# A change to a kernel

A Trainium2 kernel in raw Bass. Each change is traced through the code before it is run; then its result is given, and at the end why.

## The inputs

From the reference program:

~~~python
kernel_name = 'mk_adaln_ffn_d1_seqx_r8_0ed05b'
~~~

The reference program's inputs, by name, type and shape:

~~~text
x: float32 [2, 512, 128]
cond_512: float32 [2, 64]
L0_cond_down_project: float32 [128, 32]
L0_cond_down_gamma: float32 [64, 32]
L0_cond_down_beta: float32 [64, 32]
L0_cond_up_project: float32 [32, 128]
L0_cond_up_gamma: float32 [64, 128]
L0_cond_up_beta: float32 [64, 128]
L0_ffn_gate_W: float32 [8, 128]
L0_ffn_w1_e: float32 [8, 128, 512]
L0_ffn_w3_e: float32 [8, 128, 512]
L0_ffn_w2_e: float32 [8, 512, 128]
L0_ffn_w1_s: float32 [8, 128, 64]
L0_ffn_w3_s: float32 [8, 128, 64]
L0_ffn_w2_s: float32 [8, 64, 128]
~~~

## The kernel

This version passes the check below. Parts that the changes do not touch are left out, as marked.

~~~python
from contextlib import ExitStack
import concourse.bass as bass
from concourse import mybir
F32 = mybir.dt.float32
F32R = mybir.dt.float32r
BF16 = mybir.dt.bfloat16
I32 = mybir.dt.int32
U32 = mybir.dt.uint32
ALU = mybir.AluOpType
ACT = mybir.ActivationFunctionType
AX = mybir.AxisListType.X
P = 128
TOPK = 2
RING = 4
AHEAD = 3
RAW = 3
def build(nc, x_cols, params, w13, w2, out, B):
    D, T = x_cols.shape
    S = T // B
    TT = T // P
    TB = S // P
    E = w13.shape[1] - 1
    F = w13.shape[2] // 2
    FC = F // P
    H = 32
    C = 64
    SHARED = E
    UNITS = B * FC
    NT = TOPK * TT + E - 1
    NTP = NT + NT % 2
    PAIRS = TOPK * TT
    ALPHA = 0.5
    GATE_SHARED = ALPHA / E
    MODS = 2 * H + 2 * D
    AT_MODS, AT_COND, AT_DOWN, AT_UP = 0, MODS, MODS + B, MODS + B + H
    AT_GATE = AT_UP + D
    assert D == P and S == F == 512 and UNITS == 8 and NT == 23 and AT_GATE + E == params.shape[1]
    with ExitStack() as ctx:
        def sb(name, shape, dt=F32):
            return ctx.enter_context(nc.sbuf_tensor(name, shape, dt))
        def psum(name, shape, dt=F32):
            return ctx.enter_context(nc.psum_tensor(name, shape, dt))
        def sem(name):
            return ctx.enter_context(nc.semaphore(name))
        x2_rows = nc.dram_tensor("x2_rows", [T, 2 * D], F32R, kind="Internal").ap()
        sum_b = nc.dram_tensor("sum_b", [T + P, D], F32, kind="Internal").ap()
        sums = [out, sum_b]
        raw = sb("raw", [P, RAW, 3 * F])
        w13_hi = sb("w13_hi", [P, E + 1, 2 * F], F32R)
        w13_lo = sb("w13_lo", [P, E + 1, 2 * F], F32R)
        w2_parts = sb("w2_parts", [P, E + 1, FC, 2, D], F32R)
        pr = sb("pr", [P, params.shape[1]])
        xT = sb("xT", [P, T])
        cond_wide = sb("cond_wide", [C, B, P])
        w_down = sb("w_down", [P, B, H])
        w_up = sb("w_up", [H, B, D])
        small = sb("small", [P, T])
        inner = small[0:H]
        yT = small[:, 0:S]
        x2T = sb("x2T", [P, T])
        x2h = sb("x2h", [P, T], F32R)
        x2l = sb("x2l", [P, T], F32R)
        x2_parts = sb("x2_parts", [P, TT, 2, D], F32R)
        ident = sb("ident", [P, P])
        ident_r = sb("ident_r", [P, P], F32R)
        zeros = sb("zeros", [P, D])
        warm = sb("warm", [P, 512], BF16)
        desc = sb("desc", [P, E])
        thresholds = sb("thresholds", [P, TT])
        tile_iota = sb("tile_iota", [P, NTP])
        slot_iota = sb("slot_iota", [P, P])
        token_iota = sb("token_iota", [P, TT])
        dump_row = sb("dump_row", [P, 1])
        before = sb("before", [P, P], BF16)
# ... lines 75 to 80 left out
        chosen = sb("chosen", [P, TOPK, TT, E])
        sel = sb("sel", [P, TT, E], BF16)
        exps = sb("exps", [P, TT, E])
        exp_second = sb("exp_second", [P, TT])
        total = sb("total", [P, TT])
        gates = sb("gates", [P, TOPK, TT])
        filled = sb("filled", [P, E, TT])
        base = sb("base", [P, 4, 4 + E])
        place = sb("place", [P, TT, E])
        place_of = sb("place_of", [P, TOPK, TT, E])
        pos_f = sb("pos_f", [P, PAIRS])
        pos = sb("pos", [P, PAIRS], I32)
        in_tile = sb("in_tile", [P, PAIRS], I32)
        tile_at = sb("tile_at", [P, PAIRS], I32)
        hot_slot = sb("hot_slot", [P, PAIRS, P], F32R)
        hot_tile = sb("hot_tile", [P, PAIRS, NTP])
        payload = sb("payload", [P, PAIRS, 3], F32R)
        spread = sb("spread", [P, PAIRS, 3, NTP], F32R)
# ... lines 99 to 113 left out
        y = small[:, S + 2 * D:S + 4 * D].rearrange("p (s d) -> p s d", s=2)
        shared_rows = x2T[:].rearrange("p (j d) -> p j d", d=D)
        gu = psum("gu", [P, 4, 512])
        hT = psum("hT", [P, 2, 512])
        px = psum("px", [P, 512])
        py = psum("py", [P, 512])
        params_in, x_in = sem("params_in"), sem("x_in")
        raw_in = [sem(f"raw_in{r}") for r in range(RAW)]
        consts, consts_step, warm_ready = sem("consts"), sem("consts_step"), sem("warm_ready")
        hi_done = sem("hi_done")
        lo_vector, lo_pool = sem("lo_vector"), sem("lo_pool")
        cond_ready, mods_done, scaled = sem("cond_ready"), sem("mods_done"), sem("scaled")
        down_ready, up_ready = sem("down_ready"), sem("up_ready")
        inner_done, relu_done, adapted = sem("inner_done"), sem("relu_done"), sem("adapted")
        x2_done, x2h_done, x2l_done = sem("x2_done"), sem("x2h_done"), sem("x2l_done")
        rows_turned, rows_done, x2_stored = sem("rows_turned"), sem("rows_done"), sem("x2_stored")
        step_done = sem("step_done")
        logits_done, below_done, second_done, exps_done = (
            sem("logits_done"), sem("below_done"), sem("second_done"), sem("exps_done"))
        sel_done, places_done, hot_done, dispatched = (
            sem("sel_done"), sem("places_done"), sem("hot_done"), sem("dispatched"))
        src_ready, dst_ready, experts_ready = sem("src_ready"), sem("dst_ready"), sem("experts_ready")
        g_done, u_done, silu_done, h_done = sem("g_done"), sem("u_done"), sem("silu_done"), sem("h_done")
        hh_done, hl_done = sem("hh_done"), sem("hl_done")
        unit_added = sem("unit_added")
        yT_copied, y_turned, shared_done = sem("yT_copied"), sem("y_turned"), sem("shared_done")
        gathered = [sem(f"gathered{r}") for r in range(RING)]
        scattered = [sem(f"scattered{s}") for s in range(2)]
# ... lines 142 to 145 left out
        def expert_at(n):
            return SHARED if n == 0 else n - 1
        def lo_count(n):
            if n in LO_ON_POOL:
                return lo_pool, 2 * (LO_ON_POOL.index(n) + 1)
            return lo_vector, 2 * sum(m not in LO_ON_POOL for m in range(n + 1))
        def w2_raw(r):
            return raw[:, r, 2 * F:3 * F].rearrange("p (c d) -> p c d", c=FC)
        def tile_loop(eng, first, last, step):
            rounds = (last - first + 1) // RING
            with eng.Fori(0, rounds) as i:
                for k in range(RING):
                    step(RING * i + (first + k), i + (first + k) // RING, (first + k) % RING)
            for t in range(first + RING * rounds, last + 1):
                step(t, t // RING, t % RING)
        @block.sync
        def _(sp):
            sp.dma_start(pr[:], params).then_inc(params_in, 16)
            sp.dma_start(xT[:], x_cols).then_inc(x_in, 16)
            for n in range(E + 1):
                e, r = expert_at(n), n % RAW
                if n >= RAW:
                    split_by, count = lo_count(n - RAW)
                    sp.wait_ge(split_by, count)
                sp.dma_start(raw[:, r, 0:2 * F], w13[:, e]).then_inc(raw_in[r], 16)
                sp.dma_start(raw[:, r, 2 * F:3 * F], w2[:, e]).then_inc(raw_in[r], 16)
                if n == 2:
                    sp.wait_ge(consts, 1)
                    sp.dma_start(out[T:T + P], zeros[:]).then_inc(zeros_set, 16)
                    sp.dma_start(sum_b.rearrange("(a p) d -> p a d", p=P),
                                 zeros[:].unsqueeze(1).to_broadcast([P, TT + 1, D])).then_inc(zeros_set, 16)
                if n in (STORE_AFTER, STORE_AFTER + 1):
                    b = n - STORE_AFTER
                    sp.wait_ge(rows_done, b + 1)
                    sp.dma_start(x2_rows.rearrange("(j p) d -> p j d", p=P)[:, TB * b:TB * b + TB].bitcast(F32),
                                 x2_parts[:, TB * b:TB * b + TB].rearrange("p j k d -> p j (k d)").bitcast(F32)
                                 ).then_inc(x2_stored, 16)
            for b in range(B):
                sp.wait_ge(shared_done, b + 1)
                sp.dma_start(out[S * b:S * b + S].rearrange("(j p) d -> p j d", p=P),
                             shared_rows[:, TB * b:TB * b + TB]).then_inc(sums_set, 16)
            sp.wait_ge(sums_set, 16 * B)
            sp.wait_ge(zeros_set, 16 * 2)
            sp.wait_ge(x2_stored, 16 * B)
        @block.gpsimd
        def _(pool):
            nc.gpsimd.memset(warm[:], 0.0).then_inc(warm_ready, 1)
            nc.gpsimd.memset(ident[:], 0.0).then_inc(consts_step, 1)
            nc.gpsimd.memset(before[:], 0.0).then_inc(consts_step, 1)
            nc.gpsimd.memset(ones[:], 1.0).then_inc(consts_step, 1)
            pool.wait_ge(consts_step, 3)
            nc.gpsimd.affine_select(out=ident[:], in_=ident[:], compare_op=ALU.not_equal, fill=1.0,
                                    base=0, pattern=[[-1, P]], channel_multiplier=1).then_inc(consts_step, 1)
            nc.gpsimd.affine_select(out=before[:], in_=before[:], compare_op=ALU.is_ge, fill=1.0,
                                    base=0, pattern=[[-1, P]], channel_multiplier=1).then_inc(consts_step, 1)
            pool.wait_ge(consts_step, 5)
            nc.gpsimd.tensor_copy(ident_r[:], ident[:]).then_inc(consts_step, 1)
            for ap, pattern, start, per_partition in (
                (desc[:], [[-1, E]], E, 0),
                (thresholds[:], [[P, TT]], 0, 0),
                (tile_iota[:], [[1, NTP]], 0, 0),
                (slot_iota[:], [[1, P]], 0, 0),
                (token_iota[:], [[P, TT]], 1, 1),
                (dump_row[:], [[0, 1]], T + 1, 1),
            ):
                nc.gpsimd.iota(ap, pattern=pattern, base=start, channel_multiplier=per_partition,
                               allow_small_or_imprecise_dtypes=True).then_inc(consts_step, 1)
            nc.gpsimd.memset(zeros[:], 0.0).then_inc(consts_step, 1)
            pool.wait_ge(consts_step, 13)
            nc.gpsimd.memset(thresholds[:, 0:1], -1.0).then_inc(consts, 1)
            def weights_lo(n, part):
                e, r = expert_at(n), n % RAW
                pool.wait_ge(hi_done, n + 1)
                if part == 0:
                    nc.gpsimd.tensor_tensor(w13_lo[:, e], raw[:, r, 0:2 * F], w13_hi[:, e].bitcast(F32),
                                            ALU.subtract).then_inc(lo_pool, 1)
                else:
                    nc.gpsimd.tensor_tensor(w2_parts[:, e, :, 1], w2_raw(r), w2_parts[:, e, :, 0].bitcast(F32),
                                            ALU.subtract).then_inc(lo_pool, 1)
            def unit_lo(u):
                pool.wait_ge(hh_done, u + 1)
                nc.gpsimd.tensor_tensor(hl[:, u % 2], h[:, u % 2], hh[:, u % 2].bitcast(F32),
                                        ALU.subtract).then_inc(hl_done, 1)
            for n in LO_ON_POOL:
                weights_lo(n, 0)
# ... lines 231 to 233 left out
            def gather(t):
                if t >= RING:
                    pool.wait_ge(xT_done, t - RING + 1)
                nc.gpsimd.indirect_dma_start(
                    out=xg[:, t % RING], out_offset=None, in_=x2_rows,
                    in_offset=bass.IndirectOffsetOnAxis(ap=src_idx[:, t:t + 1], axis=0),
                ).then_inc(gathered[t % RING], 16)
            def scatter_add(t):
                pool.wait_ge(y_out, t + 1)
                if t >= 2:
                    pool.wait_ge(scattered[t % 2], 16 * (t // 2))
                nc.gpsimd.indirect_dma_start(
                    out=sums[t % 2], out_offset=bass.IndirectOffsetOnAxis(ap=dst_idx[:, t:t + 1], axis=0),
                    in_=y[:, t % 2], in_offset=None, compute_op=ALU.add,
                ).then_inc(scattered[t % 2], 16)
            pool.wait_ge(x2_stored, 16 * B)
            pool.wait_ge(src_ready, 1)
            for t in range(RING):
                gather(t)
                if FIRST_GATHERS + t < UNITS:
                    unit_lo(FIRST_GATHERS + t)
            for u in range(FIRST_GATHERS + RING, UNITS):
                unit_lo(u)
            pool.wait_ge(dst_ready, 1)
            pool.wait_ge(zeros_set, 16 * 2)
            pool.wait_ge(sums_set, 16 * B)
            for t in range(RING, RING + AHEAD):
                gather(t)
            for t in range(NT):
                if t + RING + AHEAD < NT:
                    gather(t + RING + AHEAD)
                scatter_add(t)
            pool.wait_ge(scattered[0], 16 * ((NT + 1) // 2))
            pool.wait_ge(scattered[1], 16 * (NT // 2))
            pool.dma_start(out[0:T], sum_b[0:T], accum_op=ALU.add,
                           max_dma_last_dim=8192).then_inc(merged, 16)
            pool.wait_ge(merged, 16)
        @block.scalar
        def _(act):
            def weights_hi(n):
                e, r = expert_at(n), n % RAW
                act.wait_ge(raw_in[r], 32 * (n // RAW + 1))
                nc.scalar.activation(w13_hi[:, e], raw[:, r, 0:2 * F], ACT.Copy)
                nc.scalar.activation(w2_parts[:, e, :, 0], w2_raw(r), ACT.Copy).then_inc(hi_done, 1)
            def silu_g(n, s):
                act.wait_ge(g_done, n + 1)
                nc.scalar.activation(silu[:, s], gu[:, s], ACT.Silu).then_inc(silu_done, 1)
            def rows_out(b):
                act.wait_ge(rows_turned, b + 1)
                nc.scalar.activation(x2_parts[:, TB * b:TB * b + TB].rearrange("p j k d -> p (j k d)"),
                                     hT[:].rearrange("p k c -> p (k c)"), ACT.Copy).then_inc(rows_done, 1)
            def unit_hi(u):
                act.wait_ge(h_done, u + 1)
                if u >= 2:
                    act.wait_ge(unit_added, u - 1)
                nc.scalar.activation(hh[:, u % 2], h[:, u % 2], ACT.Copy).then_inc(hh_done, 1)
            def shared_out(b):
                act.wait_ge(y_turned, b + 1)
                nc.scalar.activation(shared_rows[:, TB * b:TB * b + TB].rearrange("p j d -> p (j d)"), py[:],
                                     ACT.Copy).then_inc(shared_done, 1)
            weights_hi(0)
            weights_hi(1)
            for b in range(B):
                act.wait_ge(inner_done, b + 1)
                nc.scalar.activation(inner[:, S * b:S * b + S], gu[0:H, 2 + b], ACT.Relu).then_inc(relu_done, 1)
            for b in range(B):
                act.wait_ge(x2_done, b + 1)
                nc.scalar.activation(x2h[:, S * b:S * b + S], x2T[:, S * b:S * b + S], ACT.Copy).then_inc(x2h_done, 1)
            weights_hi(2)
            rows_out(0)
            act.wait_ge(second_done, 1)
            nc.scalar.activation(exps[:], below[:, 0], ACT.Exp).then_inc(exps_done, 1)
            nc.scalar.activation(exp_second[:], top[:, 1], ACT.Exp).then_inc(exps_done, 1)
            silu_g(0, 0)
            rows_out(1)
            for u in range(1, UNITS):
                silu_g(u, u % 2)
                unit_hi(u - 1)
                if u in (1, 3, 4):
                    weights_hi((3, 0, 4, 5)[u - 1])
                if u == FC + 2:
                    shared_out(0)
            def split_x(t, s):
                act.wait_ge(xT_done, t + 1)
                nc.scalar.activation(xs[:, s].rearrange("p k q -> p (k q)"), px[:, 0:2 * P],
                                     ACT.Copy).then_inc(xs_done, 1)
            def split_h(t, s):
                act.wait_ge(hT_done, t + 1)
                nc.scalar.activation(hh[:, s], hT[:, s], ACT.Copy).then_inc(hh_done, 1)
            def y_first(t, s):
                act.wait_ge(y_done, t + 1)
                nc.scalar.activation(y_main[:, s], py[:, 0:D], ACT.Copy).then_inc(y_main_done, 1)
            unit_hi(UNITS - 1)
            split_x(0, 0)
            def step(t, turn, r):
                s = r % 2
                silu_g(UNITS + t, s)
                split_x(t + 1, 1 - s)
                if not isinstance(t, int) or t >= 1:
                    split_h(t - 1, 1 - s)
                if not isinstance(t, int) or t >= 2:
                    y_first(t - 2, s)
# ... lines 336 to 346 left out
            y_first(NT - 2, (NT - 2) % 2)
            y_first(NT - 1, (NT - 1) % 2)
        @block.vector
        def _(dve):
            tt, ts, stt = nc.vector.tensor_tensor, nc.vector.tensor_scalar, nc.vector.scalar_tensor_tensor
            reduce = nc.vector.tensor_reduce
            steps = [0]
            def step_on(ins, wait=True):
                steps[0] += 1
                ins.then_inc(step_done, 1)
                if wait:
                    dve.wait_ge(step_done, steps[0])
            def wide(a):
                return a.unsqueeze(2).to_broadcast([P, TT, E])
            def weights_lo(n):
                e, r = expert_at(n), n % RAW
                dve.wait_ge(hi_done, n + 1)
                tt(w13_lo[:, e], raw[:, r, 0:2 * F], w13_hi[:, e].bitcast(F32), ALU.subtract).then_inc(lo_vector, 1)
                tt(w2_parts[:, e, :, 1], w2_raw(r), w2_parts[:, e, :, 0].bitcast(F32),
                   ALU.subtract).then_inc(lo_vector, 1)
            def unit_mix(u):
                dve.wait_ge(u_done, u + 1)
                dve.wait_ge(silu_done, u + 1)
                if u >= 2:
                    dve.wait_ge(hl_done, u - 1)
                stt(h[:, u % 2], silu[:, u % 2], GATE_SHARED, gu[:, 2 + u % 2], ALU.mult, ALU.mult).then_inc(h_done, 1)
            def yT_out(b):
                dve.wait_ge(unit_added, FC * (b + 1))
                if b:
                    dve.wait_ge(y_turned, b)
                tt(yT, hT[:, 0], xT[:, S * b:S * b + S], ALU.add).then_inc(yT_copied, 1)
            dve.wait_ge(params_in, 16)
            nc.vector.tensor_copy(cond_wide[:], pr[0:C, AT_COND:AT_COND + B].unsqueeze(2).to_broadcast([C, B, P])
                                  ).then_inc(cond_ready, 1)
            dve.wait_ge(mods_done, 1)
            tt(w_down[:], gu[:, 0:2, 0:H], pr[:, AT_DOWN:AT_DOWN + H].unsqueeze(1).to_broadcast([P, B, H]),
               ALU.mult).then_inc(scaled, 1)
            tt(w_up[:], gu[0:H, 0:2, 2 * H:2 * H + D], pr[0:H, AT_UP:AT_UP + D].unsqueeze(1).to_broadcast([H, B, D]),
               ALU.mult).then_inc(scaled, 1)
            dve.wait_ge(scaled, 1)
            tt(w_down[:], w_down[:], gu[:, 0:2, H:2 * H], ALU.add).then_inc(down_ready, 1)
            dve.wait_ge(scaled, 2)
            tt(w_up[:], w_up[:], gu[0:H, 0:2, 2 * H + D:2 * H + 2 * D], ALU.add).then_inc(up_ready, 1)
            step_on(nc.vector.memset(base[:], 0.0), wait=False)
            weights_lo(1)
            dve.wait_ge(x_in, 16)
            for b in range(B):
                dve.wait_ge(adapted, b + 1)
                tt(x2T[:, S * b:S * b + S], hT[:, b], xT[:, S * b:S * b + S], ALU.add).then_inc(x2_done, 1)
            for b in range(B):
                dve.wait_ge(x2h_done, b + 1)
                tt(x2l[:, S * b:S * b + S], x2T[:, S * b:S * b + S], x2h[:, S * b:S * b + S].bitcast(F32),
                   ALU.subtract).then_inc(x2l_done, 1)
            dve.wait_ge(consts, 1)
            desc_w = desc[:].unsqueeze(1).to_broadcast([P, TT, E])
            def pick(k, logits, signal):
                step_on(reduce(top[:, k], logits, AX, ALU.max))
                tt(below[:, k], logits, wide(top[:, k]), ALU.subtract).then_inc(signal, 1)
                dve.wait_ge(signal, 1)
                step_on(stt(cand[:], below[:, k], 0.0, desc_w, ALU.is_equal, ALU.mult))
                step_on(reduce(best[:], cand[:], AX, ALU.max))
                step_on(tt(chosen[:, k], cand[:], wide(best[:]), ALU.is_equal))
            dve.wait_ge(logits_done, 1)
            pick(0, px[:, 0:TT * E].rearrange("p (j e) -> p j e", e=E), below_done)
            step_on(stt(left[:], chosen[:, 0], -1e30, below[:, 0], ALU.mult, ALU.add))
            pick(1, left[:], second_done)
            tt(sel[:], chosen[:, 0], chosen[:, 1], ALU.add).then_inc(sel_done, 1)
            unit_mix(0)
            dve.wait_ge(exps_done, 1)
            step_on(reduce(total[:], exps[:], AX, ALU.add))
            step_on(nc.vector.reciprocal(gates[:, 0], total[:]))
            dve.wait_ge(exps_done, 2)
            step_on(tt(gates[:, 1], gates[:, 0], exp_second[:], ALU.mult))
            step_on(ts(gates[:], gates[:], 1.0 - ALPHA, None, ALU.mult))
            dve.wait_ge(places_done, 1)
            step_on(tt(filled[:], px[:, TT * E:TT * E + E].unsqueeze(2).to_broadcast([P, E, TT]),
                       thresholds[:].unsqueeze(1).to_broadcast([P, E, TT]), ALU.is_gt))
            step_on(reduce(base[:, 0, 4:], filled[:], AX, ALU.add))
            for k, by in enumerate((1, 2, 4)):
                step_on(tt(base[:, k + 1, 4:], base[:, k, 4:], base[:, k, 4 - by:4 - by + E], ALU.add))
            unit_mix(1)
            step_on(stt(place[:], base[:, 3, 3:3 + E].unsqueeze(1).to_broadcast([P, TT, E]), float(P),
                        px[:, 0:TT * E].rearrange("p (j e) -> p j e", e=E), ALU.mult, ALU.add))
            step_on(tt(place_of[:], chosen[:], place[:].unsqueeze(1).to_broadcast([P, TOPK, TT, E]), ALU.mult))
            step_on(reduce(pos_f[:], place_of[:].rearrange("p k j e -> p (k j) e"), AX, ALU.add))
            step_on(nc.vector.tensor_copy(pos[:], pos_f[:]))
            step_on(ts(in_tile[:], pos[:], P - 1, None, ALU.bitwise_and), wait=False)
            step_on(ts(tile_at[:], pos[:], P.bit_length() - 1, None, ALU.logical_shift_right))
            step_on(tt(hot_tile[:], tile_at[:].unsqueeze(2).to_broadcast([P, PAIRS, NTP]),
                       tile_iota[:].unsqueeze(1).to_broadcast([P, PAIRS, NTP]), ALU.is_equal), wait=False)
            for k in range(TOPK):
                step_on(nc.vector.tensor_copy(payload[:, TT * k:TT * k + TT, 0], token_iota[:]), wait=False)
            flat_gates = gates[:].rearrange("p k j -> p (k j)")
            step_on(nc.vector.tensor_copy(payload[:, :, 1], flat_gates))
            step_on(tt(payload[:, :, 2], flat_gates, payload[:, :, 1].bitcast(F32), ALU.subtract))
            unit_mix(2)
            step_on(tt(spread[:], hot_tile[:].unsqueeze(2).to_broadcast([P, PAIRS, 3, NTP]),
                       payload[:].bitcast(F32).unsqueeze(3).to_broadcast([P, PAIRS, 3, NTP]), ALU.mult), wait=False)
            for k in range(TOPK):
                tt(hot_slot[:, TT * k:TT * k + TT], in_tile[:, TT * k:TT * k + TT].unsqueeze(2).to_broadcast([P, TT, P]),
                   slot_iota[:].unsqueeze(1).to_broadcast([P, TT, P]), ALU.is_equal).then_inc(hot_done, 1)
                if k == 0:
                    unit_mix(3)
            step_on(tt(passed[:], tile_iota[:].unsqueeze(2).to_broadcast([P, NTP, E]),
                       base[:, 3, 4:].unsqueeze(1).to_broadcast([P, NTP, E]), ALU.is_ge))
            step_on(reduce(expert_of[:], passed[:], AX, ALU.add))
            ts(tile_expert[:], expert_of[:], float(E - 1), None, ALU.min).then_inc(experts_ready, 1)
            unit_mix(4)
            dve.wait_ge(dispatched, 1)
            step_on(nc.vector.tensor_copy(slot_info[:], px[:, 0:3 * NTP].rearrange("p (c t) -> p c t", c=3)))
            ts(src_idx[:], slot_info[:, 0], -1.0, 0.0, ALU.add, ALU.max).then_inc(src_ready, 1)
            step_on(tt(slot_gate[:], slot_info[:, 1], slot_info[:, 2], ALU.add), wait=False)
            step_on(ts(empty[:], slot_info[:, 0], 0.0, dump_row[:, 0:1], ALU.is_equal, ALU.mult))
            stt(dst_idx[:], slot_info[:, 0], -1.0, empty[:], ALU.add, ALU.add).then_inc(dst_ready, 1)
            unit_mix(5)
            yT_out(0)
            weights_lo(3)
            unit_mix(6)
            weights_lo(4)
            unit_mix(7)
            weights_lo(5)
            def mix(t, s):
                dve.wait_ge(u_done, UNITS + t + 1)
                dve.wait_ge(silu_done, UNITS + t + 1)
                stt(h[:, s], silu[:, s], slot_gate[:, bass.ds(t, 1)], gu[:, 2 + s], ALU.mult,
                    ALU.mult).then_inc(h_done, 1)
            def split_h(t, s):
                dve.wait_ge(hh_done, UNITS + t + 1)
                tt(hl[:, s], hT[:, s], hh[:, s].bitcast(F32), ALU.subtract).then_inc(hl_done, 1)
            def y_rows(t, s, sent):
                dve.wait_ge(y_main_done, t + 1)
                if sent is not None:
                    dve.wait_ge(scattered[s], 16 * sent)
                tt(y[:, s], y_main[:, s], py[:, D:2 * D], ALU.add).then_inc(y_out, 1)
            yT_out(1)
            def step(t, turn, r):
                s = r % 2
                mix(t, s)
                if not isinstance(t, int) or t >= 1:
                    split_h(t - 1, 1 - s)
                if not isinstance(t, int) or t >= 4:
                    y_rows(t - 2, s, RING // 2 * turn + r // 2 - 1)
                elif t >= 2:
                    y_rows(t - 2, s, None)
# ... lines 491 to 499 left out
        def _(pe):
            mm = nc.tensor.matmul
            pe.wait_ge(warm_ready, 1)
            for _ in range(WARM):
                mm(py[:], warm[:, 0:P], warm[:], start=True, stop=True)
            pe.wait_ge(cond_ready, 1)
            for b in range(B):
                i = mm(gu[:, b, 0:MODS], cond_wide[:, b], pr[0:C, AT_MODS:AT_MODS + MODS], start=True, stop=True)
            i.then_inc(mods_done, 1)
            pe.wait_ge(x_in, 16)
            pe.wait_ge(down_ready, 1)
            for b in range(B):
                mm(gu[0:H, 2 + b], w_down[:, b], xT[:, S * b:S * b + S], start=True, stop=True).then_inc(inner_done, 1)
            pe.wait_ge(up_ready, 1)
            for b in range(B):
                pe.wait_ge(relu_done, b + 1)
                mm(hT[:, b], w_up[:, b], inner[:, S * b:S * b + S], start=True, stop=True).then_inc(adapted, 1)
            for j in range(TT):
                pe.wait_ge(x2_done, j // TB + 1)
                i = mm(px[:, E * j:E * j + E], x2T[:, P * j:P * j + P], pr[:, AT_GATE:AT_GATE + E],
                       start=True, stop=True)
            i.then_inc(logits_done, 1)
            def unit1(u):
                b, c, s = u // FC, u % FC, u % 2
                pe.wait_ge(x2l_done, b + 1)
                if u >= 2:
                    pe.wait_ge(h_done, u - 1)
                tokens = slice(S * b, S * b + S)
                for part, done in ((0, g_done), (1, u_done)):
                    cols = slice(F * part + P * c, F * part + P * c + P)
                    acc = gu[:, 2 * part + s]
                    mm(acc, w13_hi[:, SHARED, cols], x2h[:, tokens], start=True, stop=False)
                    mm(acc, w13_hi[:, SHARED, cols], x2l[:, tokens], start=False, stop=False)
                    mm(acc, w13_lo[:, SHARED, cols], x2h[:, tokens], start=False, stop=True).then_inc(done, 1)
            def unit2(u):
                b, c, s = u // FC, u % FC, u % 2
                pe.wait_ge(hl_done, u + 1)
                if u == FC:
                    pe.wait_ge(yT_copied, 1)
                hi, lo = w2_parts[:, SHARED, c, 0], w2_parts[:, SHARED, c, 1]
                mm(hT[:, 0], hi, hh[:, s], start=(c == 0), stop=False)
                mm(hT[:, 0], lo, hh[:, s], start=False, stop=False)
                mm(hT[:, 0], hi, hl[:, s], start=False, stop=(c == FC - 1)).then_inc(unit_added, 1)
            def turn_y(b):
                pe.wait_ge(yT_copied, b + 1)
                if b:
                    pe.wait_ge(shared_done, b)
                for j in range(TB):
                    i = nc.tensor.transpose(py[:, P * j:P * j + P], yT[:, P * j:P * j + P], ident[:])
                i.then_inc(y_turned, 1)
            def turn_rows(b):
                pe.wait_ge(x2l_done, b + 1)
                if b:
                    pe.wait_ge(rows_done, b)
                for j in range(TB):
                    for k, part in enumerate((x2h, x2l)):
                        i = nc.tensor.transpose(
                            hT[:, j // 2, 256 * (j % 2) + P * k:256 * (j % 2) + P * k + P].bitcast(F32R),
                            part[:, S * b + P * j:S * b + P * j + P], ident_r[:])
                i.then_inc(rows_turned, 1)
# ... lines 560 to 569 left out
            for j in range(TT):
                i = mm(px[:, TT * E:TT * E + E], ones[:], sel[:, j], start=(j == 0), stop=(j == TT - 1))
            i.then_inc(places_done, 1)
            turn_rows(1)
            unit1(1)
# ... lines 575 to 594 left out
            def transpose_x(t, turn, r):
                pe.wait_ge(gathered[r], 16 * (turn + 1))
                for k in range(2):
                    i = nc.tensor.transpose(px[:, P * k:P * k + P].bitcast(F32R), xg[:, r, P * k:P * k + P], ident_r[:])
                i.then_inc(xT_done, 1)
            expert = [pe.alloc_register(f"expert{r}") for r in range(RING)]
            def load_expert(t, r):
                pe.reg_load(expert[r], tile_expert[0:1, bass.ds(t, 1)])
            def layer1(t, r, load=True):
                e, s = pe.snap(expert[r], min_val=0, max_val=E), r % 2
                pe.wait_ge(xs_done, t + 1)
                for part, done in ((0, g_done), (1, u_done)):
                    if part and load:
                        load_expert(t + 1, (r + 1) % RING)
                    acc = gu[:, 2 * part + s]
                    cols = slice(part * F, part * F + F)
                    mm(acc, xs[:, s, 0], w13_hi[:, bass.ds(e, 1), cols], start=True, stop=False)
                    mm(acc, xs[:, s, 0], w13_lo[:, bass.ds(e, 1), cols], start=False, stop=False)
                    mm(acc, xs[:, s, 1], w13_hi[:, bass.ds(e, 1), cols], start=False, stop=True).then_inc(done, 1)
            def transpose_h(t, s):
                pe.wait_ge(h_done, UNITS + t + 1)
                for c in range(FC):
                    i = nc.tensor.transpose(hT[:, s, P * c:P * c + P], h[:, s, P * c:P * c + P], ident[:])
                i.then_inc(hT_done, 1)
            def layer2(t, r, first=False):
                e, s = pe.snap(expert[r], min_val=0, max_val=E), r % 2
                pe.wait_ge(hl_done, UNITS + t + 1)
                if first:
                    pe.wait_ge(shared_done, B)
                else:
                    pe.wait_ge(y_out, t)
                for c in range(FC):
                    f = slice(P * c, P * c + P)
                    mm(py[:, 0:2 * D], hh[:, s, f],
                       w2_parts[:, bass.ds(e, 1), c].rearrange("p e k d -> p (e k d)"), start=(c == 0), stop=False)
                    i = mm(py[:, 0:D], hl[:, s, f],
                           w2_parts[:, bass.ds(e, 1), c, 0].rearrange("p e d -> p (e d)"),
                           start=False, stop=(c == FC - 1))
                i.then_inc(y_done, 1)
            def step(t, turn, r):
                layer1(t, r)
                if not isinstance(t, int) or t >= 1:
                    transpose_x(t + 1, turn + (r + 1) // RING, (r + 1) % RING)
                    transpose_h(t - 1, (r + 1) % 2)
                if not isinstance(t, int) or t >= 2:
                    layer2(t - 2, (r + 2) % RING, first=isinstance(t, int) and t == 2)
# ... lines 641 to 655 left out
            tile_loop(pe, LOOP_FROM, NT - 2, step)
            layer1(NT - 1, (NT - 1) % RING, load=False)
            transpose_h(NT - 2, (NT - 2) % 2)
            layer2(NT - 3, (NT - 3) % RING)
            transpose_h(NT - 1, (NT - 1) % 2)
            layer2(NT - 2, (NT - 2) % RING)
            layer2(NT - 1, (NT - 1) % RING)
WARM = 12
STORE_AFTER = 4
FIRST_GATHERS = 5
LOOP_FROM = 6
LO_ON_POOL = (0, 2)
def kernel(**inputs):
    import numpy as np
    import concourse.bacc as bacc
    from concourse.bass_utils import run_bass_kernel_spmd
    given = {k: np.asarray(v) for k, v in inputs.items()}
    x = given["x"]
    B, S, D = x.shape
    E, _, F = given["L0_ffn_w1_e"].shape
    w1_s, w3_s, w2_s = (given["L0_ffn_" + n] for n in ("w1_s", "w3_s", "w2_s"))
    w1 = np.concatenate([given["L0_ffn_w1_e"].transpose(1, 0, 2), w1_s.transpose(1, 0, 2).reshape(D, 1, F)], axis=1)
    w3 = np.concatenate([given["L0_ffn_w3_e"].transpose(1, 0, 2), w3_s.transpose(1, 0, 2).reshape(D, 1, F)], axis=1)
    w2 = np.concatenate([given["L0_ffn_w2_e"], w2_s.reshape(1, F, D)], axis=0)
    small = [np.concatenate([given["L0_cond_" + n] for n in ("down_gamma", "down_beta", "up_gamma", "up_beta")], axis=1),
             given["cond_512"].T, given["L0_cond_down_project"], given["L0_cond_up_project"], given["L0_ffn_gate_W"].T]
    params = np.concatenate([np.pad(a, ((0, 128 - a.shape[0]), (0, 0))) for a in small], axis=1)
    laid = {
        "x_cols": x.reshape(B * S, D).T,
        "params": params,
        "w13": np.concatenate([w1, w3], axis=2),
        "w2": w2.reshape(E + 1, F // 128, 128, D).transpose(2, 0, 1, 3).reshape(128, E + 1, F // 128 * D),
    }
    nc = bacc.Bacc("TRN2", target_bir_lowering=False, num_devices=1)
    arrays, args = {}, []
    for name, a in laid.items():
        a = np.ascontiguousarray(a)
        arrays["in_" + name] = a
        args.append(nc.dram_tensor("in_" + name, a.shape, mybir.dt.from_np(a.dtype), kind="ExternalInput").ap())
    args.append(nc.dram_tensor("out_0", (B * S + 128, D), F32, kind="ExternalOutput").ap())
    build(nc, *args, B)
    result = run_bass_kernel_spmd(nc, [arrays], core_ids=[0]).results[0]["out_0"]
    return result[:B * S].reshape(B, S, D)
~~~

## The check

Each version is built for the chip and then run in the instruction-level simulator with its race detector on. The run must end, and the outputs must be finite and agree with the reference within bounds. A version can fail by a data race, a semaphore race, a deadlock, NaN or inf, wrong values, a read of memory that it has not written, or a refusal by the build. The simulator fills memory that was never written with NaN and refuses most reads of bytes that still belong to an earlier tile.

## Change 1, to the kernel above

~~~diff
--- before.py
+++ after.py
@@ -61,6 +61,7 @@
         x2h = sb("x2h", [P, T], F32R)
         x2l = sb("x2l", [P, T], F32R)
         x2_parts = sb("x2_parts", [P, TT, 2, D], F32R)
+        gate_parts = sb("gate_parts", [P, 2, E], F32R)
         ident = sb("ident", [P, P])
         ident_r = sb("ident_r", [P, P], F32R)
         zeros = sb("zeros", [P, D])
@@ -118,7 +119,8 @@
         px = psum("px", [P, 512])
         py = psum("py", [P, 512])
         params_in, x_in = sem("params_in"), sem("x_in")
-        raw_in = [sem(f"raw_in{r}") for r in range(RAW)]
+        w13_in = [sem(f"w13_in{r}") for r in range(RAW)]
+        w2_in = [sem(f"w2_in{r}") for r in range(RAW)]
         consts, consts_step, warm_ready = sem("consts"), sem("consts_step"), sem("warm_ready")
         hi_done = sem("hi_done")
         lo_vector, lo_pool = sem("lo_vector"), sem("lo_pool")
@@ -127,7 +129,7 @@
         inner_done, relu_done, adapted = sem("inner_done"), sem("relu_done"), sem("adapted")
         x2_done, x2h_done, x2l_done = sem("x2_done"), sem("x2h_done"), sem("x2l_done")
         rows_turned, rows_done, x2_stored = sem("rows_turned"), sem("rows_done"), sem("x2_stored")
-        step_done = sem("step_done")
+        step_done, gate_done, slot_done = sem("step_done"), sem("gate_done"), sem("slot_done")
         logits_done, below_done, second_done, exps_done = (
             sem("logits_done"), sem("below_done"), sem("second_done"), sem("exps_done"))
         sel_done, places_done, hot_done, dispatched = (
@@ -167,8 +169,8 @@
                 if n >= RAW:
                     split_by, count = lo_count(n - RAW)
                     sp.wait_ge(split_by, count)
-                sp.dma_start(raw[:, r, 0:2 * F], w13[:, e]).then_inc(raw_in[r], 16)
-                sp.dma_start(raw[:, r, 2 * F:3 * F], w2[:, e]).then_inc(raw_in[r], 16)
+                sp.dma_start(raw[:, r, 0:2 * F], w13[:, e]).then_inc(w13_in[r], 16)
+                sp.dma_start(raw[:, r, 2 * F:3 * F], w2[:, e]).then_inc(w2_in[r], 16)
                 if n == 2:
                     sp.wait_ge(consts, 1)
                     sp.dma_start(out[T:T + P], zeros[:]).then_inc(zeros_set, 16)
@@ -212,10 +214,13 @@
                                allow_small_or_imprecise_dtypes=True).then_inc(consts_step, 1)
             nc.gpsimd.memset(zeros[:], 0.0).then_inc(consts_step, 1)
             pool.wait_ge(consts_step, 13)
+            for k in range(TOPK):
+                nc.gpsimd.tensor_copy(payload[:, TT * k:TT * k + TT, 0], token_iota[:]).then_inc(consts_step, 1)
+            pool.wait_ge(consts_step, 15)
             nc.gpsimd.memset(thresholds[:, 0:1], -1.0).then_inc(consts, 1)
             def weights_lo(n, part):
                 e, r = expert_at(n), n % RAW
-                pool.wait_ge(hi_done, n + 1)
+                pool.wait_ge(hi_done, 2 * n + part + 1)
                 if part == 0:
                     nc.gpsimd.tensor_tensor(w13_lo[:, e], raw[:, r, 0:2 * F], w13_hi[:, e].bitcast(F32),
                                             ALU.subtract).then_inc(lo_pool, 1)
@@ -272,8 +277,9 @@
         def _(act):
             def weights_hi(n):
                 e, r = expert_at(n), n % RAW
-                act.wait_ge(raw_in[r], 32 * (n // RAW + 1))
-                nc.scalar.activation(w13_hi[:, e], raw[:, r, 0:2 * F], ACT.Copy)
+                act.wait_ge(w13_in[r], 16 * (n // RAW + 1))
+                nc.scalar.activation(w13_hi[:, e], raw[:, r, 0:2 * F], ACT.Copy).then_inc(hi_done, 1)
+                act.wait_ge(w2_in[r], 16 * (n // RAW + 1))
                 nc.scalar.activation(w2_parts[:, e, :, 0], w2_raw(r), ACT.Copy).then_inc(hi_done, 1)
             def silu_g(n, s):
                 act.wait_ge(g_done, n + 1)
@@ -292,14 +298,10 @@
                 nc.scalar.activation(shared_rows[:, TB * b:TB * b + TB].rearrange("p j d -> p (j d)"), py[:],
                                      ACT.Copy).then_inc(shared_done, 1)
             weights_hi(0)
-            weights_hi(1)
-            for b in range(B):
-                act.wait_ge(inner_done, b + 1)
-                nc.scalar.activation(inner[:, S * b:S * b + S], gu[0:H, 2 + b], ACT.Relu).then_inc(relu_done, 1)
             for b in range(B):
                 act.wait_ge(x2_done, b + 1)
                 nc.scalar.activation(x2h[:, S * b:S * b + S], x2T[:, S * b:S * b + S], ACT.Copy).then_inc(x2h_done, 1)
-            weights_hi(2)
+            weights_hi(1)
             rows_out(0)
             act.wait_ge(second_done, 1)
             nc.scalar.activation(exps[:], below[:, 0], ACT.Exp).then_inc(exps_done, 1)
@@ -309,8 +311,8 @@
             for u in range(1, UNITS):
                 silu_g(u, u % 2)
                 unit_hi(u - 1)
-                if u in (1, 3, 4):
-                    weights_hi((3, 0, 4, 5)[u - 1])
+                if u in HI_AFTER_UNIT:
+                    weights_hi(2 + HI_AFTER_UNIT.index(u))
                 if u == FC + 2:
                     shared_out(0)
             def split_x(t, s):
@@ -350,7 +352,13 @@
         def _(dve):
             tt, ts, stt = nc.vector.tensor_tensor, nc.vector.tensor_scalar, nc.vector.scalar_tensor_tensor
             reduce = nc.vector.tensor_reduce
-            steps = [0]
+            steps, gate_steps, slot_steps = [0], [0], [0]
+            def gate_step(ins):
+                gate_steps[0] += 1
+                ins.then_inc(gate_done, 1)
+            def slot_step(ins):
+                slot_steps[0] += 1
+                ins.then_inc(slot_done, 1)
             def step_on(ins, wait=True):
                 steps[0] += 1
                 ins.then_inc(step_done, 1)
@@ -360,8 +368,9 @@
                 return a.unsqueeze(2).to_broadcast([P, TT, E])
             def weights_lo(n):
                 e, r = expert_at(n), n % RAW
-                dve.wait_ge(hi_done, n + 1)
+                dve.wait_ge(hi_done, 2 * n + 1)
                 tt(w13_lo[:, e], raw[:, r, 0:2 * F], w13_hi[:, e].bitcast(F32), ALU.subtract).then_inc(lo_vector, 1)
+                dve.wait_ge(hi_done, 2 * n + 2)
                 tt(w2_parts[:, e, :, 1], w2_raw(r), w2_parts[:, e, :, 0].bitcast(F32),
                    ALU.subtract).then_inc(lo_vector, 1)
             def unit_mix(u):
@@ -379,16 +388,22 @@
             nc.vector.tensor_copy(cond_wide[:], pr[0:C, AT_COND:AT_COND + B].unsqueeze(2).to_broadcast([C, B, P])
                                   ).then_inc(cond_ready, 1)
             dve.wait_ge(mods_done, 1)
-            tt(w_down[:], gu[:, 0:2, 0:H], pr[:, AT_DOWN:AT_DOWN + H].unsqueeze(1).to_broadcast([P, B, H]),
+            tt(w_down[:], gu[:, 2:4, 0:H], pr[:, AT_DOWN:AT_DOWN + H].unsqueeze(1).to_broadcast([P, B, H]),
                ALU.mult).then_inc(scaled, 1)
+            step_on(nc.vector.memset(base[:], 0.0), wait=False)
+            dve.wait_ge(scaled, 1)
+            tt(w_down[:], w_down[:], gu[:, 2:4, H:2 * H], ALU.add).then_inc(down_ready, 1)
+            step_on(nc.vector.tensor_copy(gate_parts[:, 0], pr[:, AT_GATE:AT_GATE + E]))
+            step_on(tt(gate_parts[:, 1], pr[:, AT_GATE:AT_GATE + E], gate_parts[:, 0].bitcast(F32), ALU.subtract),
+                    wait=False)
+            dve.wait_ge(mods_done, 2)
             tt(w_up[:], gu[0:H, 0:2, 2 * H:2 * H + D], pr[0:H, AT_UP:AT_UP + D].unsqueeze(1).to_broadcast([H, B, D]),
                ALU.mult).then_inc(scaled, 1)
-            dve.wait_ge(scaled, 1)
-            tt(w_down[:], w_down[:], gu[:, 0:2, H:2 * H], ALU.add).then_inc(down_ready, 1)
             dve.wait_ge(scaled, 2)
             tt(w_up[:], w_up[:], gu[0:H, 0:2, 2 * H + D:2 * H + 2 * D], ALU.add).then_inc(up_ready, 1)
-            step_on(nc.vector.memset(base[:], 0.0), wait=False)
-            weights_lo(1)
+            for b in range(B):
+                dve.wait_ge(inner_done, b + 1)
+                ts(inner[:, S * b:S * b + S], gu[0:H, 2 + b], 0.0, None, ALU.max).then_inc(relu_done, 1)
             dve.wait_ge(x_in, 16)
             for b in range(B):
                 dve.wait_ge(adapted, b + 1)
@@ -411,37 +426,52 @@
             step_on(stt(left[:], chosen[:, 0], -1e30, below[:, 0], ALU.mult, ALU.add))
             pick(1, left[:], second_done)
             tt(sel[:], chosen[:, 0], chosen[:, 1], ALU.add).then_inc(sel_done, 1)
+            dve.wait_ge(exps_done, 1)
+            gate_step(reduce(total[:], exps[:], AX, ALU.add))
+            dve.wait_ge(places_done, 1)
+            slot_step(tt(filled[:], px[:, TT * E:TT * E + E].unsqueeze(2).to_broadcast([P, E, TT]),
+                         thresholds[:].unsqueeze(1).to_broadcast([P, E, TT]), ALU.is_gt))
+            dve.wait_ge(gate_done, gate_steps[0])
+            gate_step(nc.vector.reciprocal(total[:], total[:]))
+            dve.wait_ge(slot_done, slot_steps[0])
+            slot_step(reduce(base[:, 0, 4:], filled[:], AX, ALU.add))
+            dve.wait_ge(gate_done, gate_steps[0])
+            gate_step(ts(gates[:, 0], total[:], 1.0 - ALPHA, None, ALU.mult))
+            dve.wait_ge(slot_done, slot_steps[0])
+            slot_step(tt(base[:, 1, 4:], base[:, 0, 4:], base[:, 0, 3:3 + E], ALU.add))
+            dve.wait_ge(exps_done, 2)
+            gate_step(stt(gates[:, 1], total[:], 1.0 - ALPHA, exp_second[:], ALU.mult, ALU.mult))
+            dve.wait_ge(slot_done, slot_steps[0])
+            slot_step(tt(base[:, 2, 4:], base[:, 1, 4:], base[:, 1, 2:2 + E], ALU.add))
+            dve.wait_ge(gate_done, gate_steps[0])
+            flat_gates = gates[:].rearrange("p k j -> p (k j)")
+            gate_step(nc.vector.tensor_copy(payload[:, :, 1], flat_gates))
+            dve.wait_ge(slot_done, slot_steps[0])
+            slot_step(tt(base[:, 3, 4:], base[:, 2, 4:], base[:, 2, 0:E], ALU.add))
+            dve.wait_ge(gate_done, gate_steps[0])
+            gate_step(tt(payload[:, :, 2], flat_gates, payload[:, :, 1].bitcast(F32), ALU.subtract))
+            dve.wait_ge(slot_done, slot_steps[0])
+            slot_step(stt(place[:], base[:, 3, 3:3 + E].unsqueeze(1).to_broadcast([P, TT, E]), float(P),
+                          px[:, 0:TT * E].rearrange("p (j e) -> p j e", e=E), ALU.mult, ALU.add))
             unit_mix(0)
-            dve.wait_ge(exps_done, 1)
-            step_on(reduce(total[:], exps[:], AX, ALU.add))
-            step_on(nc.vector.reciprocal(gates[:, 0], total[:]))
-            dve.wait_ge(exps_done, 2)
-            step_on(tt(gates[:, 1], gates[:, 0], exp_second[:], ALU.mult))
-            step_on(ts(gates[:], gates[:], 1.0 - ALPHA, None, ALU.mult))
-            dve.wait_ge(places_done, 1)
-            step_on(tt(filled[:], px[:, TT * E:TT * E + E].unsqueeze(2).to_broadcast([P, E, TT]),
-                       thresholds[:].unsqueeze(1).to_broadcast([P, E, TT]), ALU.is_gt))
-            step_on(reduce(base[:, 0, 4:], filled[:], AX, ALU.add))
-            for k, by in enumerate((1, 2, 4)):
-                step_on(tt(base[:, k + 1, 4:], base[:, k, 4:], base[:, k, 4 - by:4 - by + E], ALU.add))
+            dve.wait_ge(slot_done, slot_steps[0])
+            slot_step(tt(place_of[:], chosen[:], place[:].unsqueeze(1).to_broadcast([P, TOPK, TT, E]), ALU.mult))
+            dve.wait_ge(slot_done, slot_steps[0])
+            slot_step(reduce(pos_f[:], place_of[:].rearrange("p k j e -> p (k j) e"), AX, ALU.add))
+            dve.wait_ge(slot_done, slot_steps[0])
+            slot_step(nc.vector.tensor_copy(pos[:], pos_f[:]))
+            dve.wait_ge(slot_done, slot_steps[0])
+            slot_step(ts(tile_at[:], pos[:], P.bit_length() - 1, None, ALU.logical_shift_right))
+            slot_step(ts(in_tile[:], pos[:], P - 1, None, ALU.bitwise_and))
             unit_mix(1)
-            step_on(stt(place[:], base[:, 3, 3:3 + E].unsqueeze(1).to_broadcast([P, TT, E]), float(P),
-                        px[:, 0:TT * E].rearrange("p (j e) -> p j e", e=E), ALU.mult, ALU.add))
-            step_on(tt(place_of[:], chosen[:], place[:].unsqueeze(1).to_broadcast([P, TOPK, TT, E]), ALU.mult))
-            step_on(reduce(pos_f[:], place_of[:].rearrange("p k j e -> p (k j) e"), AX, ALU.add))
-            step_on(nc.vector.tensor_copy(pos[:], pos_f[:]))
-            step_on(ts(in_tile[:], pos[:], P - 1, None, ALU.bitwise_and), wait=False)
-            step_on(ts(tile_at[:], pos[:], P.bit_length() - 1, None, ALU.logical_shift_right))
-            step_on(tt(hot_tile[:], tile_at[:].unsqueeze(2).to_broadcast([P, PAIRS, NTP]),
-                       tile_iota[:].unsqueeze(1).to_broadcast([P, PAIRS, NTP]), ALU.is_equal), wait=False)
-            for k in range(TOPK):
-                step_on(nc.vector.tensor_copy(payload[:, TT * k:TT * k + TT, 0], token_iota[:]), wait=False)
-            flat_gates = gates[:].rearrange("p k j -> p (k j)")
-            step_on(nc.vector.tensor_copy(payload[:, :, 1], flat_gates))
-            step_on(tt(payload[:, :, 2], flat_gates, payload[:, :, 1].bitcast(F32), ALU.subtract))
+            dve.wait_ge(slot_done, slot_steps[0])
+            slot_step(tt(hot_tile[:], tile_at[:].unsqueeze(2).to_broadcast([P, PAIRS, NTP]),
+                         tile_iota[:].unsqueeze(1).to_broadcast([P, PAIRS, NTP]), ALU.is_equal))
+            dve.wait_ge(gate_done, gate_steps[0])
+            dve.wait_ge(slot_done, slot_steps[0])
+            slot_step(tt(spread[:], hot_tile[:].unsqueeze(2).to_broadcast([P, PAIRS, 3, NTP]),
+                         payload[:].bitcast(F32).unsqueeze(3).to_broadcast([P, PAIRS, 3, NTP]), ALU.mult))
             unit_mix(2)
-            step_on(tt(spread[:], hot_tile[:].unsqueeze(2).to_broadcast([P, PAIRS, 3, NTP]),
-                       payload[:].bitcast(F32).unsqueeze(3).to_broadcast([P, PAIRS, 3, NTP]), ALU.mult), wait=False)
             for k in range(TOPK):
                 tt(hot_slot[:, TT * k:TT * k + TT], in_tile[:, TT * k:TT * k + TT].unsqueeze(2).to_broadcast([P, TT, P]),
                    slot_iota[:].unsqueeze(1).to_broadcast([P, TT, P]), ALU.is_equal).then_inc(hot_done, 1)
@@ -452,6 +482,7 @@
             step_on(reduce(expert_of[:], passed[:], AX, ALU.add))
             ts(tile_expert[:], expert_of[:], float(E - 1), None, ALU.min).then_inc(experts_ready, 1)
             unit_mix(4)
+            weights_lo(2)
             dve.wait_ge(dispatched, 1)
             step_on(nc.vector.tensor_copy(slot_info[:], px[:, 0:3 * NTP].rearrange("p (c t) -> p c t", c=3)))
             ts(src_idx[:], slot_info[:, 0], -1.0, 0.0, ALU.add, ALU.max).then_inc(src_ready, 1)
@@ -460,10 +491,10 @@
             stt(dst_idx[:], slot_info[:, 0], -1.0, empty[:], ALU.add, ALU.add).then_inc(dst_ready, 1)
             unit_mix(5)
             yT_out(0)
+            unit_mix(6)
             weights_lo(3)
-            unit_mix(6)
+            unit_mix(7)
             weights_lo(4)
-            unit_mix(7)
             weights_lo(5)
             def mix(t, s):
                 dve.wait_ge(u_done, UNITS + t + 1)
@@ -503,9 +534,10 @@
             for _ in range(WARM):
                 mm(py[:], warm[:, 0:P], warm[:], start=True, stop=True)
             pe.wait_ge(cond_ready, 1)
-            for b in range(B):
-                i = mm(gu[:, b, 0:MODS], cond_wide[:, b], pr[0:C, AT_MODS:AT_MODS + MODS], start=True, stop=True)
-            i.then_inc(mods_done, 1)
+            for bank, part in ((2, slice(0, 2 * H)), (0, slice(2 * H, MODS))):
+                for b in range(B):
+                    i = mm(gu[:, bank + b, part], cond_wide[:, b], pr[0:C, part], start=True, stop=True)
+                i.then_inc(mods_done, 1)
             pe.wait_ge(x_in, 16)
             pe.wait_ge(down_ready, 1)
             for b in range(B):
@@ -515,9 +547,11 @@
                 pe.wait_ge(relu_done, b + 1)
                 mm(hT[:, b], w_up[:, b], inner[:, S * b:S * b + S], start=True, stop=True).then_inc(adapted, 1)
             for j in range(TT):
-                pe.wait_ge(x2_done, j // TB + 1)
-                i = mm(px[:, E * j:E * j + E], x2T[:, P * j:P * j + P], pr[:, AT_GATE:AT_GATE + E],
-                       start=True, stop=True)
+                logits, rows = px[:, E * j:E * j + E], slice(P * j, P * j + P)
+                pe.wait_ge(x2l_done, j // TB + 1)
+                mm(logits, x2h[:, rows], gate_parts[:, 0], start=True, stop=False)
+                mm(logits, x2h[:, rows], gate_parts[:, 1], start=False, stop=False)
+                i = mm(logits, x2l[:, rows], gate_parts[:, 0], start=False, stop=True)
             i.then_inc(logits_done, 1)
             def unit1(u):
                 b, c, s = u // FC, u % FC, u % 2
@@ -660,11 +694,12 @@
             transpose_h(NT - 1, (NT - 1) % 2)
             layer2(NT - 2, (NT - 2) % RING)
             layer2(NT - 1, (NT - 1) % RING)
-WARM = 12
+WARM = 6
+HI_AFTER_UNIT = (1, 2, 3, 4)
 STORE_AFTER = 4
 FIRST_GATHERS = 5
 LOOP_FROM = 6
-LO_ON_POOL = (0, 2)
+LO_ON_POOL = (0, 1)
 def kernel(**inputs):
     import numpy as np
     import concourse.bacc as bacc
~~~

### Trace

1. The hunks in order.
- SBUF: new `gate_parts` [P,2,E] F32R.
- Semaphores: `raw_in` splits into `w13_in[r]` and `w2_in[r]`; `gate_done` and `slot_done` are new.
- SP: the two raw loads increment separate semaphores.
- Pool: copies `token_iota` into `payload[...,0]`, and waits on `2*n+part+1`.
- ACT: `hi_done` rises twice per n. Relu is removed, `weights_hi(1)` moves after x2h, and n=2..5 follow units 1..4.
- DVE: takes over Relu, splits w_down from w_up, makes `gate_parts`, and interleaves gate and slot chains with their own counters. `unit_mix(0..2)` and the weights_lo calls move.
- PE: the mods product is in two parts (banks 2,3 then 0,1), and logits are three F32R products.
- Constants: WARM 6, `LO_ON_POOL` (0,1).

2. Sizes: TT=8, and NT=23 gives E=8, so n runs 0..8. UNITS=8, TB=4. `gate_parts` adds 64 bytes per partition, too small to justify a sum.

3. Mods. The first pass writes `gu[:, 2+b, 0:64]`, and `i.then_inc(mods_done, 1)` inside the bank loop gives 1. The second writes `gu[:, b, 64:320]`, giving 2. DVE reads `gu[:, 2:4, 0:H]` at mods_done 1 while PE may be writing banks 0 and 1: different banks. The w_up reads use `2*H:` onward of banks 0,1 after `dve.wait_ge(mods_done, 2)`. Could the inner product overwrite bank 2 under a w_down read? PE waits for `down_ready`, carried by the add, which itself follows `scaled` 1. While PE writes banks 2,3, DVE reads only 0,1. The columns and banks agree.

4. Relu on DVE. `ts(inner[...], gu[0:H, 2 + b], 0.0, None, ALU.max)` waits for inner_done b+1; with b=0 it reads bank 2 while PE may write bank 3. PE's up product waits for `relu_done` b+1. unit1(0) later writes banks 0 and 2 behind x2l_done, which follows adapted and hence relu and up_ready. The operand is one PSUM tensor and the output is SBUF, which VectorE may use. No DVE cycle arises, since `down_ready` is issued before the wait on inner_done.

5. `gate_parts`. The memset is step 1 and the copy step 2, waited; the subtraction is step 3 without a wait. Who orders step 3 before PE's read? PE waits for `x2l_done`, raised by a later DVE instruction. The Trainium skill's PSUM page calls the VectorE queue strict FIFO, with updates attached to an engine instruction firing on completion; x2l also lies behind waits on PE and ACT work. The same step-2 wait covers `base` before its reuse.

6. Logits. `x2h` and `x2l` are F32R, and `gate_parts` is written as F32R; N=8 is even and K=128. Each j opens with start=True and closes before j+1 starts, so clearing the bank's bits harms no open group, as the PSUM page explains. Could dropping lo×lo flip a top-2 choice? Both factors of that term are rounding remainders, so it is second order; a flip needs a very close tie. A small residual risk remains.

7. `hi_done`. ACT runs n=0,1,2,... and gives 2n+1 after w13, 2n+2 after w2. Pool's waits are 1,2 for n=0 and 3,4 for n=1. DVE n=2 waits 5 then 6; n=5 waits 11 then 12. Each matches the half read. Load semaphores: n=0 waits 16, n=3 waits 32 on slot 0, n=8 waits 48 on slot 2. A slot's next load follows both lo halves, so only one DMA per semaphore is in flight.

8. SP's reuse of raw. n=3 waits lo_pool 2 and n=4 lo_pool 4. n=5 waits `lo_count(2)`, lo_vector 2, n=6 waits 4 and n=8 waits 8. DVE order is 2,3,4,5, so counts name the right expert. Lines 231-233, 336-346 and 491-499 are left out; the remaining weight calls and any waits there are not seen.

9. Can n=5 deadlock? It needs DVE's `weights_lo(2)`, placed after `unit_mix(4)`. That mix needs u_done 5, silu_done 5 and hl_done 3. ACT at u=4 issues silu_g(4) and unit_hi(3) first, then blocks in weights_hi(5) for raw n=5. hl_done 3 needs unit_hi(2), issued at u=3. weights_hi(2) is issued at u=1 and needs only the initial slot-2 load, so DVE proceeds, lo_vector reaches 2, raw 5 loads and ACT resumes. weights_hi(4) at u=3 needs lo_pool 4, which needs weights_hi(1), already issued.

10. The store of b=1 comes after n=5's load and before n=6's wait, so x2_stored 32 does not need weights_lo(3). Pool then gathers and does unit_lo(5), whose hl_done 6 serves unit_mix(7). `unit_mix(6)` needs hl_done 5. ACT's shared_out(0) at u=6 needs yT_out(0), which still precedes unit_mix(6). No cycle appears in printed lines; PE's unit order at 575-594 is left out.

11. DVE now waits for places_done before `unit_mix(0)`. places needs `sel_done`, issued earlier; unit1(1) is printed after places and unit1(2) waits h_done 1. exps_done needs rows_out(0), fed by turn_rows, which waits on x2l and, for b=1, rows_done 1. ACT's rows_out(1) does not need h. Lines 560-569 are left out, but the printed unit1 requires no mix for u=0.

12. Gate chain. total is waited before the in-place reciprocal, and the reciprocal before `gates[:,0]`. `gates[:,1]` = total·0.5·exp_second after exps_done 2, equal to the old product. The payload copy waits for gate count 4, the remainder for 5, and spread for 6. Every read-after-write has a wait, as the Trainium skill's VectorE page demands.

13. Slot chain. filled 1, base row 0 at 2, rows 1 to 3 at 3..5 with offsets 3,2,0, place 6. place_of, pos_f, pos and tile_at each wait for the predecessor; in_tile also needs only pos. hot_tile waits for both, spread for hot_tile. hot_slot reads in_tile after those waits. place reads px long before hot_done can let a dispatch product overwrite px.

14. `payload[...,0]`. Thirteen consts_step increments precede; two copies make 15, waited before `consts`. DVE waits `consts` 1 before any of this. `token_iota` is complete at 13. Ids to 1024 were also converted to F32R before, and the operands are SBUF, legal on Pool. The removed DVE copies leave no unmet wait.

15. Weighing: no fault is found in printed lines. The riskiest new access is PE's read of `gate_parts[:, 1]`, whose writer's own count nobody waits on; `pe.wait_ge(x2l_done, j // TB + 1)` closes it through FIFO order. Residual risks are a tie flip in routing and an unseen wait depending on old counts. The forecast is a pass.

Verdict before the run: it passes the check (chance of passing: 85 in 100).

### Result

The version passed the check.

## Why change 1 passed

A near version failed with a data race:

~~~text
PsumBankConflict: PSUM bank conflict (core 0): DVE READ(gu) and the earlier PE WRITE(gu) both use PSUM bank 0, partitions 0-31, and nothing orders them: the earlier instruction is PE instruction #9 and engine DVE is only synchronized with PE instructions through #8.
Prior Instruction I-890 :  PE Matmult out=[dt.float32@gu_set+64:[[2048, 128], [1, 256]]] in=[dt.float32@pr_set+64:[[490, 64], [1, 256]], dt.float32@cond_wide_set:[[256, 64], [1, 128]]] start_tensor_calc=True stop_tensor_calc=True tile_size=(64, 128) tile_position=(0, 0) 
[cut]
~~~

From that version to this one:

~~~diff
--- before.py
+++ after.py
@@ -389,9 +389,9 @@
                                   ).then_inc(cond_ready, 1)
             dve.wait_ge(mods_done, 1)
-            tt(w_down[:], gu[:, 0:2, 0:H], pr[:, AT_DOWN:AT_DOWN + H].unsqueeze(1).to_broadcast([P, B, H]),
+            tt(w_down[:], gu[:, 2:4, 0:H], pr[:, AT_DOWN:AT_DOWN + H].unsqueeze(1).to_broadcast([P, B, H]),
                ALU.mult).then_inc(scaled, 1)
             step_on(nc.vector.memset(base[:], 0.0), wait=False)
             dve.wait_ge(scaled, 1)
-            tt(w_down[:], w_down[:], gu[:, 0:2, H:2 * H], ALU.add).then_inc(down_ready, 1)
+            tt(w_down[:], w_down[:], gu[:, 2:4, H:2 * H], ALU.add).then_inc(down_ready, 1)
             step_on(nc.vector.tensor_copy(gate_parts[:, 0], pr[:, AT_GATE:AT_GATE + E]))
             step_on(tt(gate_parts[:, 1], pr[:, AT_GATE:AT_GATE + E], gate_parts[:, 0].bitcast(F32), ALU.subtract),
@@ -535,7 +535,7 @@
                 mm(py[:], warm[:, 0:P], warm[:], start=True, stop=True)
             pe.wait_ge(cond_ready, 1)
-            for part in (slice(0, 2 * H), slice(2 * H, MODS)):
+            for bank, part in ((2, slice(0, 2 * H)), (0, slice(2 * H, MODS))):
                 for b in range(B):
-                    i = mm(gu[:, b, part], cond_wide[:, b], pr[0:C, part], start=True, stop=True)
+                    i = mm(gu[:, bank + b, part], cond_wide[:, b], pr[0:C, part], start=True, stop=True)
                 i.then_inc(mods_done, 1)
             pe.wait_ge(x_in, 16)
~~~

The riskiest place is the split of the mods product. PE's first pass raises `mods_done` to 1, and DVE then reads its results for `w_down` while PE may still be issuing the second pass, columns 64 to 319.

The line that keeps this safe is `for bank, part in ((2, slice(0, 2 * H)), (0, slice(2 * H, MODS))):` together with the reads `gu[:, 2:4, 0:H]` and `gu[:, 2:4, H:2 * H]`. The first pass sits in banks 2 and 3, the second in banks 0 and 1.

The near version used `gu[:, b, part]` for both passes and read `gu[:, 0:2, ...]`. Its message names PE instruction #9, writing `gu_set+64` with 256 columns, against a DVE read of bank 0, with DVE synchronized only through #8. Six warm products and two of the first pass make 8, so #9 is the second pass, b=0. The DVE read is likely one of the two w_down instructions; the printed message does not name it. The columns are disjoint, yet the bank is shared. The PSUM skill page states the rule: guard by bank × quadrant, not by address; the message enforces it.

The later overlaps hold too: `dve.wait_ge(mods_done, 2)` precedes the w_up reads, and `down_ready` precedes PE's inner product into banks 2 and 3.

On a chip. No chip run of this version is shown, and a pass in the simulator leaves that open.

The trace in hindsight. Step 3 decided it: it asked about the read at `mods_done` 1 and closed it with "different banks". Step 15 ranked `gate_parts` as the riskiest access instead; the near run points to the banks.

Step 3 is false in "While PE writes banks 2,3, DVE reads only 0,1": after `inner_done` 1 the Relu line may read bank 2 while PE writes bank 3, as step 4 itself says. Those banks differ, so the conclusion stands.

The counts recomputed in steps 7 to 14 agree with the code. Steps 8, 10 and 11 rested partly on left-out lines. The pass settles, for this simulator run, the routing doubt of step 6 and the unseen waits.

To carry over. When one PSUM product is split so that a consumer can start on the first part, check that the part still being written lies in another bank (or quadrant) than the part being read; disjoint columns are not enough.
